# Decoder layer with relative-position attention, slot-attention rounds and block-quantised feed-forward

A Trainium2 kernel in raw Bass, and a series of changes to it. Each change is traced through the code, then its result is given.

The kernel runs its stages in turn: attention, residual join and layer norm, gated slot-attention rounds, then a feed-forward stage over 16 blocks of 112 tokens. In the feed-forward stage each engine but the sync engine runs its own stream of `step(b)` calls, driven by `by_pairs`, which peels leading steps, loops over pairs and finishes with four peeled steps. The tensor engine transposes and multiplies into PSUM, the scalar engine evacuates and applies SiLU, and the vector engine does the layer norms, the gating product and most of each quantisation. The Pool engine finishes the quantisations and takes powers, while the sync engine stores the results. Most buffers are doubled by block parity `u`, and explicit semaphore counts order writers and readers on different engines.

## The inputs

The reference program's inputs, by name, type and shape:

~~~text
x: float32 [16, 112, 256]
ctx_1024: float32 [16, 375, 256]
L0_attn_Wq: float32 [256, 256]
L0_attn_bq: float32 [256]
L0_attn_Wk: float32 [256, 256]
L0_attn_bk: float32 [256]
L0_attn_Wv: float32 [256, 256]
L0_attn_bv: float32 [256]
L0_attn_Wo: float32 [256, 256]
L0_attn_bo: float32 [256]
L0_attn_relpos_table: float32 [128, 256]
L0_attn_ln_gamma: float32 [256]
L0_attn_ln_beta: float32 [256]
L0_attn_Wrk: float32 [256, 256]
L0_attn_brk: float32 [256]
L0_attn_Wrq: float32 [256, 256]
L0_attn_brq: float32 [256]
L0_xattn_Wq: float32 [256, 256]
L0_xattn_Wk: float32 [256, 256]
L0_xattn_Wv: float32 [256, 256]
L0_xattn_gru_wih: float32 [768, 256]
L0_xattn_gru_whh: float32 [768, 256]
L0_xattn_gru_bih: float32 [768]
L0_xattn_gru_bhh: float32 [768]
L0_xattn_slot_norm_w: float32 [256]
L0_xattn_input_norm_w: float32 [256]
L0_ffn_w_gate: float32 [704, 256]
L0_ffn_w_up: float32 [704, 256]
L0_ffn_w_down: float32 [256, 704]
~~~

## The kernel

This version passes the check below. Parts that the changes do not touch are left out, as marked.

~~~python
from contextlib import ExitStack
import concourse.bass as bass
from concourse import mybir
F32 = mybir.dt.float32
I32 = mybir.dt.int32
ALU = mybir.AluOpType
ACT = mybir.ActivationFunctionType
AX = mybir.AxisListType
P = 128
B, S, D = 16, 112, 256
NH, HD, WIN = 16, 16, 128
M_CTX = 375
I_FF = 704
T = B * S
KT = D // P
HH = NH // 2
BH = B * HH
LN_EPS = 1e-5
NEG = -1.0e30
def decoder_kernel(nc, a, out, debug=None):
    with ExitStack() as ctx:
        ident = ctx.enter_context(nc.sbuf_tensor("ident", [P, P], F32))
        x_tok = ctx.enter_context(nc.sbuf_tensor("x_tok", [S, B, D], F32))
# ... lines 24 to 26 left out
        x_T = ctx.enter_context(nc.sbuf_tensor("x_T1", [P, KT, T], F32))
        w_gu = ctx.enter_context(nc.sbuf_tensor("w_gu", [WR, 2 * WT, D], F32))
        w_dn = ctx.enter_context(nc.sbuf_tensor("w_dn", [P, KT, I_FF], F32))
# ... lines 30 to 35 left out
        feed_forward(nc, ident, x_tok, x_T, w_gu, w_dn, out)
def after(eng, sem, count):
    if not (isinstance(count, int) and count <= 0):
        eng.wait_ge(sem, count)
def wait_apart(eng, settled, sem, count):
    if isinstance(count, int):
        after(eng, sem, count)
    else:
        count = eng.to_reg(count)
        eng.wait_ge(*settled)
        eng.wait_ge(sem, count)
def steps(eng, n, body, head=1, tail=0):
    for i in range(head):
        body(i)
    with eng.Fori(head, n - tail) as i:
        body(i)
    for i in range(n - tail, n):
        body(i)
def by_pairs(eng, step):
    for b in range(6):
        step(b, b % 2)
    with eng.Fori(3, B // 2 - 2) as n:
        step(2 * n, 0)
        step(2 * n + 1, 1)
    for b in range(B - 4, B):
        step(b, b % 2)
def exists(b):
    return not isinstance(b, int) or 0 <= b < B
BLK = 16
QK = 8
EXPONENT = 0x7F800000
SHRINK = 1.0 - 2.0 ** -23
MAGIC = 1.5 * 2.0 ** 22
WR = 88
WT = I_FF // WR
# ... lines 71 to 73 left out
        self.amax = sb(name + "_amax", [parts, self.nb])
        self.scale = sb(name + "_scale", [parts, self.nb])
        self.inv = sb(name + "_inv", [parts, self.nb])
        self.y = sb(name + "_y", [parts, n])
        self.m = sb(name + "_m", [parts, n])
def blocks(t):
    return t.rearrange("p (n k) -> p n k", k=BLK)
def over(t, parts, nb):
    return t[:, :].unsqueeze(2).broadcast_to([parts, nb, BLK])
def quantise(eng, q, src, done, count, i, before=None):
    if i:
        eng.wait_ge(before or done, count)
    if i == 0:
        ins = eng.tensor_reduce(q.amax[:, :], blocks(src), AX.X, ALU.max, apply_absolute_value=True)
    elif i == 1:
        ins = eng.tensor_scalar(q.scale[:, :], q.amax[:, :], 1.0 / 6.0, 1e-12, ALU.mult, ALU.max)
    elif i == 2:
        ins = eng.reciprocal(q.inv[:, :], q.scale[:, :])
    elif i == 3:
        ins = eng.scalar_tensor_tensor(out=blocks(q.y[:, :]), in0=blocks(src), scalar=SHRINK, in1=over(q.inv, q.parts, q.nb),
                                       op0=ALU.mult, op1=ALU.mult)
    elif i == 4:
        ins = eng.tensor_scalar(q.m[:, :].bitcast(I32), q.y[:, :].bitcast(I32), EXPONENT, None, ALU.bitwise_and)
    elif i == 5:
        ins = eng.tensor_scalar(q.m[:, :], q.m[:, :], 1.0, MAGIC, ALU.max, ALU.mult)
    elif i == 6:
        ins = eng.tensor_tensor(q.y[:, :], q.y[:, :], q.m[:, :], ALU.add)
    else:
        ins = eng.tensor_tensor(q.y[:, :], q.y[:, :], q.m[:, :], ALU.subtract)
    ins.then_inc(done, 1)
def row(v, parts):
    return v.rearrange("(o n) -> o n", o=1).broadcast_to([parts, v.shape[0]])
def dump(nc, out, t):
    with nc.semaphore("dump_sem") as s, nc.Block() as block:
        @block.sync
        def _(sp):
            sp.dma_start(out.rearrange("b s d -> s b d"), t[:, :, :]).then_inc(s, 16)
            sp.wait_ge(s, 16)
def project_and_attend(nc, a, ident, o_tok):
    with ExitStack() as ctx:
        def sb(name, shape, dt=F32):
            return ctx.enter_context(nc.sbuf_tensor(name, shape, dt))
        def sem(name):
            return ctx.enter_context(nc.semaphore(name))
        q_scr = nc.dram_tensor("q_scratch", [4, P, T], F32, kind="Internal").ap()
# ... lines 119 to 124 left out
def project(nc, a, ident, qk_T, v_tok, rel_T, head_mask, q_scr):
    PAIR = 2 * S
    NP = B // 2
    with ExitStack() as ctx:
        def sb(name, shape, dt=F32):
            return ctx.enter_context(nc.sbuf_tensor(name, shape, dt))
        def ps(name, shape):
            return ctx.enter_context(nc.psum_tensor(name, shape, F32))
        def sem(name):
            return ctx.enter_context(nc.semaphore(name))
# ... lines 135 to 172 left out
        def _(sp):
            def load(i, slot):
                sp.dma_start(x_in[:, slot], a["x"][bass.ds(2 * i, 2)].rearrange("b s d -> s b d")).then_inc(s_x[slot], 16)
            def store(i):
                sp.wait_ge(s_qke, i + 1)
                sp.dma_start(q_scr[:, :, bass.ds(i * PAIR, PAIR)].rearrange("k p t -> p k t"),
                             qk_T[:, :, bass.ds(i * PAIR, PAIR)]).then_inc(s_scr, 16)
            load(0, 0)
            load(1, 1)
            def two(n):
                for u in range(2):
                    sp.wait_ge(s_tr, 2 * n + u + 1)
                    load(2 * n + u + 2, u)
                    store(2 * n + u)
            steps(sp, NP // 2 - 1, two)
            store(NP - 2)
            store(NP - 1)
            sp.wait_ge(s_scr, 16 * NP)
        @block.gpsimd
        def _(pool):
            pool.memset(ident[:, :], 0.0).then_inc(s_id, 1)
            pool.memset(head_mask[:, :], 1.0).then_inc(s_mask, 1)
            pool.memset(half_neg[:, :], -0.5).then_inc(s_const, 1)
            pool.memset(v_tok[:, :, :, HD:HD + 1], 1.0).then_inc(s_const, 1)
            pool.memset(rel_T[:, :, :], 0.0).then_inc(s_const, 1)
            pool.wait_ge(s_id, 1)
            pool.affine_select(out=ident[:, :], in_=ident[:, :], compare_op=ALU.not_equal, fill=1.0,
                               base=0, pattern=[[-1, P]], channel_multiplier=1).then_inc(s_id, 1)
            pool.wait_ge(s_mask, 1)
            pool.affine_select(out=head_mask[:, :], in_=head_mask[:, :], compare_op=ALU.is_ge, fill=0.0,
                               base=0, pattern=[[-HD, HH]], channel_multiplier=1).then_inc(s_mask, 1)
            pool.wait_ge(s_mask, 2)
            pool.affine_select(out=head_mask[:, :], in_=head_mask[:, :], compare_op=ALU.is_ge, fill=0.0,
                               base=HD - 1, pattern=[[HD, HH]], channel_multiplier=-1).then_inc(s_mask, 1)
            pool.wait_ge(s_const, 1)
            pool.wait_ge(s_rel, 5)
            pool.tensor_tensor(rel_rs[:, :], rel_rs[:, :], half_neg[:, :], ALU.pow).then_inc(s_relp, 1)
# ... lines 210 to 241 left out
        def _(pe):
# ... lines 243 to 259 left out
            pe.wait_ge(s_w, 6 * 16)
            def turn(i, u, count):
                pe.wait_ge(s_x[u], 16 * count)
                after(pe, s_te, i - 1)
                for b in range(2):
# ... lines 265 to 292 left out
        def _(dve):
            dve.wait_ge(s_tab, 8 * 16)
            for t in range(2):
                dve.bn_stats(rel_stat[:, t], rel_tab[:, t]).then_inc(s_rel, 1)
            dve.wait_ge(s_rel, 2)
            for t in range(2):
                dve.bn_aggr(rel_mv[:, t], rel_stat[:, t]).then_inc(s_rel, 1)
            dve.wait_ge(s_rel, 4)
            dve.tensor_scalar(rel_rs[:, :], rel_mv[:, :, 1], LN_EPS, None, ALU.add).then_inc(s_rel, 1)
            dve.wait_ge(s_relp, 1)
            for t in range(2):
                dve.tensor_scalar(rel_tab[:, t], rel_tab[:, t], rel_mv[:, t, 0:1], rel_rs[:, t:t + 1],
                                  ALU.subtract, ALU.mult).then_inc(s_rel, 1)
            dve.wait_ge(s_rel, 7)
            dve.tensor_tensor(rel_tab[:, :, :], rel_tab[:, :, :], ln_gb[:, 0:1].broadcast_to([P, 2, D]), ALU.mult).then_inc(s_rel, 1)
            dve.wait_ge(s_rel, 8)
            dve.tensor_tensor(rel_e[:, :, :], rel_tab[:, :, :], ln_gb[:, 1:2].broadcast_to([P, 2, D]), ALU.add).then_inc(s_rel, 1)
            dve.wait_ge(s_w, 6 * 16)
            dve.wait_ge(s_const, 3)
            def pairs(i):
                dve.wait_ge(s_mm, i + 1)
                dve.tensor_tensor(qk_T[:, :, bass.ds(i * PAIR, PAIR)], qk_ps[:, :, 0:PAIR],
                                  qk_bias[:, :].unsqueeze(2).broadcast_to([P, 4, PAIR]), ALU.add).then_inc(s_qke, 1)
                dve.tensor_tensor(v_tok[:, bass.ds(2 * i, 2), :, 0:HD],
                                  v_ps[0:S, :, 0:D].rearrange("s b (h d) -> s b h d", h=NH),
                                  v_bias[:, :].rearrange("s (o h d) -> s o h d", o=1, h=NH).broadcast_to([S, 2, NH, HD]),
                                  ALU.add).then_inc(s_ve, 1)
            steps(dve, NP, pairs)
def attend(nc, ident, qk_T, v_tok, rel_T, head_mask, q_scr, o_tok):
    NB = 4
    NC = S // NB
    scale = 1.0 / float(3 * HD) ** 0.5
    with ExitStack() as ctx:
        def sb(name, shape, dt=F32):
            return ctx.enter_context(nc.sbuf_tensor(name, shape, dt))
        def ps(name, shape):
            return ctx.enter_context(nc.psum_tensor(name, shape, F32))
        def sem(name):
            return ctx.enter_context(nc.semaphore(name))
# ... lines 332 to 363 left out
        NT = B
        @block.vector
        def _(dve):
            def spreads(half, base, which):
                src = qk_T[:, 2 * which:2 * which + 2].rearrange("p f (b t) -> p f b t", b=B)[:, half]
                for c in range(NC):
# ... lines 370 to 385 left out
            def neg_max(t, u):
                dve.wait_ge(s_max, t + 1)
                after(dve, s_exp, t - 1)
                dve.tensor_scalar(neg_top[:, u], top[:, u], -scale, None, ALU.mult).then_inc(s_neg, 1)
            def norm(t, b, half, u):
                dve.wait_ge(s_pv, t + 1)
# ... lines 392 to 423 left out
        def _(act):
            def relative(base, dst, half):
                for c in range(NC):
                    g = base + c
                    act.wait_ge(s_rm, g + 1)
                    act.copy(dst[:, c * NB:(c + 1) * NB].rearrange("s n m -> s (n m)"), big[0:S, c % 4, :]).then_inc(s_re, 1)
            def expo(t, u):
                act.wait_ge(s_neg, t + 1)
                for h in range(HH):
                    ins = act.activation(soft[:, u, h], soft[:, u, h], ACT.Exp, scale=scale, bias=neg_top[:, u, h:h + 1])
                ins.then_inc(s_exp, 1)
            def evac(t, u):
                act.wait_ge(s_pt, t + 1)
                after(act, s_pv, t - 1)
                act.copy(prob_T[:, u].rearrange("s (k h) j -> s k (h j)", k=2), pt_ps[0:S, :, 0:4 * S]).then_inc(s_pte, 1)
            for half in range(2):
                t0 = half * NT
                if half:
                    act.wait_ge(s_add, t0)
                    act.wait_ge(s_stage, t0)
                relative(half * 2 * NC, p2c, half)
                relative(half * 2 * NC + NC, c2p, half)
                expo(t0, 0)
                expo(t0 + 1, 1)
                def two(n):
                    for u in range(2):
                        evac(t0 + 2 * n + u, u)
                        expo(t0 + 2 * n + 2 + u, u)
                steps(act, NT // 2 - 1, two)
                evac(t0 + NT - 2, 0)
                evac(t0 + NT - 1, 1)
        @block.gpsimd
        def _(pool):
            for u in range(2):
                for h in range(HH):
                    pool.tensor_copy(rhs[0:S, u, h], ident[0:S, 0:S]).then_inc(s_one, 1)
            def stage(t, b, u):
                wait_apart(pool, (s_one, 2 * HH), s_log, t - 1)
                pool.tensor_copy(lhs[0:S, u], c2p[:, :, bass.ds(b * HH, HH)].rearrange("s i h -> s h i")).then_inc(s_stage, 1)
            for half in range(2):
                for c in range(NC):
                    pool.wait_ge(s_re, half * 2 * NC + c + 1)
                    pool.affine_select(out=p2c[:, c * NB:(c + 1) * NB], in_=p2c[:, c * NB:(c + 1) * NB],
                                       compare_op=ALU.is_ge, fill=NEG, base=-NB * c,
                                       pattern=[[-1, NB], [0, BH]], channel_multiplier=1).then_inc(s_msk, 1)
                t0 = half * NT
                pool.wait_ge(s_re, (half + 1) * 2 * NC)
                def two(n):
                    for u in range(2):
                        stage(t0 + 2 * n + u, 2 * n + u, u)
                steps(pool, NT // 2, two)
        @block.sync
        def _(sp):
            def rows(t, b, half, u):
                after(sp, s_log, t - 1)
                for dst, f in ((lhs, half), (rhs, 2 + half)):
                    src = q_scr[f].rearrange("(h d) (b t) -> d h b t", d=HD, b=B)[:, :, b]
                    sp.dma_start(dst[S:P, u], src).then_inc(s_rows[u], 16)
            for half in range(2):
                def two(n):
                    for u in range(2):
                        rows(half * NT + 2 * n + u, 2 * n + u, half, u)
                steps(sp, NT // 2, two)
        @block.tensor
        def _(pe):
            def relative(base, which, half):
                for c in range(NC):
                    g = base + c
# ... lines 492 to 498 left out
                    mm.then_inc(s_rm, 1)
            def logits(t, u, count):
                pe.wait_ge(s_stage, t + 1)
                pe.wait_ge(s_rows[u], 32 * count)
                after(pe, s_add, t - 1)
                for h in range(HH):
# ... lines 505 to 546 left out
class SlotWeights:
    def __init__(self, nc, ctx):
        def sb(name, shape):
            return ctx.enter_context(nc.sbuf_tensor(name, shape, F32))
# ... lines 551 to 557 left out
def join_and_fold(nc, a, ident, x_tok, x_T, w):
    NG = 6
    with ExitStack() as ctx:
        def sb(name, shape, dt=F32):
            return ctx.enter_context(nc.sbuf_tensor(name, shape, dt))
        def ps(name, shape):
            return ctx.enter_context(nc.psum_tensor(name, shape, F32))
        def sem(name):
            return ctx.enter_context(nc.semaphore(name))
# ... lines 567 to 615 left out
        def _(sp):
            def load(b, u):
                sp.dma_start(x_in[:, u], a["x"][b]).then_inc(s_x[u], 16)
            load(0, 0)
            load(1, 1)
            sp.dma_start(wo[:, :, :], a["Wo"].rearrange("(k p) n -> p k n", p=P)).then_inc(s_w, 16)
            sp.dma_start(bo[:, :], row(a["bo"], S)).then_inc(s_w, 16)
            with sp.Fori(0, B // 2 - 1) as n:
                for u in range(2):
                    sp.wait_ge(s_ya, 2 * n + u + 1)
                    load(2 * n + u + 2, u)
        @block.gpsimd
        def _(pool):
            pool.memset(neg_half[:, :], -0.5).then_inc(s_c, 1)
            pool.memset(w.ones[:, :], 1.0).then_inc(s_c, 1)
            pool.wait_ge(s_c, 1)
            def stage(b, u):
                wait_apart(pool, (s_c, 2), s_ot, b - 1)
                pool.tensor_copy(o_st[:, u], x_tok[:, b]).then_inc(s_st, 1)
            def finish(b, u):
                pool.wait_ge(s_var, b + 1)
                pool.tensor_tensor(rs[:, u], rs[:, u], neg_half[:, :], ALU.pow).then_inc(s_rs, 1)
                wait_apart(pool, (s_c, 2), s_yn, b + 1)
                pool.tensor_copy(x_tok[:, b], y_n[:, u]).then_inc(s_cp, 1)
            stage(0, 0)
            def two(n, last=False):
                stage(2 * n + 1, 1)
                finish(2 * n, 0)
                if not last:
                    stage(2 * n + 2, 0)
                finish(2 * n + 1, 1)
            two(0)
            with pool.Fori(1, B // 2 - 1) as n:
                two(n)
            two(B // 2 - 1, last=True)
# ... lines 651 to 670 left out
            def one(b, u):
                act.wait_ge(s_ot, b + 1)
                after(act, s_y, b - 1)
                act.copy(o_T[:, u].rearrange("p k s -> p (k s)"), ot_ps[:, 0:KT * S]).then_inc(s_ote, 1)
# ... lines 675 to 689 left out
        def _(dve):
            dve.wait_ge(s_fw, 10 * 16)
            dve.tensor_tensor(w.b_rz[:, :], bih[:, 0:4], bhh[:, 0:4], ALU.add).then_inc(s_fb, 1)
            dve.tensor_scalar(w.b_hn[:, :], bhh[:, 4:6], 0.5, None, ALU.mult).then_inc(s_fb, 1)
            dve.tensor_copy(w.b_in[:, :], bih[:, 4:6]).then_inc(s_fb, 1)
            dve.wait_ge(s_fb, 1)
            dve.tensor_scalar(w.b_rz[:, :], w.b_rz[:, :], 0.5, None, ALU.mult).then_inc(s_fb, 1)
            for k in range(KT):
                dve.wait_ge(s_f, 7 + k)
                dve.scalar_tensor_tensor(out=w.scores[:, k], in0=f_ps[:, 2, 0:D], scalar=slot_w[:, k:k + 1],
                                         in1=in_row[:, :], op0=ALU.mult, op1=ALU.mult).then_inc(s_fe, 1)
            dve.wait_ge(s_w, 32)
            def xb(b, u, count):
                dve.wait_ge(s_x[u], 16 * count)
                dve.tensor_tensor(x_in[:, u], x_in[:, u], bo[:, :], ALU.add).then_inc(s_xb, 1)
            def norm(b, u):
# ... lines 706 to 712 left out
                dve.wait_ge(s_mv, b + 1)
                dve.tensor_scalar(rs[:, u], mv[:, u, 1:2], LN_EPS, None, ALU.add).then_inc(s_var, 1)
                dve.wait_ge(s_rs, b + 1)
                after(dve, s_yt, b - 1)
# ... lines 717 to 780 left out
def rounds(nc, a, ident, x_T, w, w_gu, w_dn):
    GB = 4
    G = B // GB
    GT = GB * S
    MT, MP = 3, M_CTX // 3
    CH = GB
    R = 3
    RMS_EPS = 1e-6
    with ExitStack() as ctx:
        def sb(name, shape, dt=F32):
            return ctx.enter_context(nc.sbuf_tensor(name, shape, dt))
        def ps(name, shape):
            return ctx.enter_context(nc.psum_tensor(name, shape, F32))
        def sem(name):
            return ctx.enter_context(nc.semaphore(name))
# ... lines 796 to 865 left out
        block = ctx.enter_context(nc.Block())
        def all_rounds(eng, one):
            with eng.Fori(0, G // 2) as gg:
                for c in range(2 * R):
                    one(6 * gg + c, 2 * gg + c // R, c // R, c % R)
        ctx_rows = a["ctx"].rearrange("b m d -> (b m) d")
        def h_of(g):
            return x_T[:, :, bass.ds(g * GT, GT)]
        @block.sync
        def _(sp):
            def load(g, v):
                sp.dma_start(cn[:, v], ctx_rows[bass.ds(g * GB * M_CTX, GB * M_CTX)].rearrange("(t m) d -> m t d", m=MP)).then_inc(s_ctx[v], 16)
            load(0, 0)
            for i, name in enumerate(("w_gate", "w_up")):
                sp.dma_start(w_gu[:, i * WT:(i + 1) * WT], a[name].rearrange("(t r) d -> r t d", r=WR)).then_inc(s_w, 16)
            sp.dma_start(w_dn[:, :, :], a["w_down"].rearrange("(k p) i -> p k i", p=P)).then_inc(s_w, 16)
            with sp.Fori(0, G // 2) as gg:
                for v in range(2):
                    wait_apart(sp, (s_k, 2), s_h, (2 * gg + v) * R * KT + KT)
                    load((2 * gg + 1) if v == 0 else 2 - 2 * gg, 1 - v)
        def chunk_tiles(v, k):
            return slice(k * CH, (k + 1) * CH)
        @block.gpsimd
        def _(pool):
            pool.memset(nhalf[:, :], -0.5).then_inc(s_k, 1)
            pool.memset(eps[:, :], D * RMS_EPS).then_inc(s_k, 1)
            pool.wait_ge(s_k, 2)
            def chunk(n, v, k, u):
                wait_apart(pool, (s_k, 2), s_csq, n + 1)
                pool.tensor_scalar(rstd[:, u], ssq[:, u], 1.0 / D, RMS_EPS, ALU.mult, ALU.add).then_inc(s_cvar, 1)
                pool.wait_ge(s_cvar, n + 1)
                pool.tensor_tensor(rstd[:, u], rstd[:, u], nhalf[:, :], ALU.pow).then_inc(s_crs, 1)
                pool.wait_ge(s_crs, n + 1)
                t = cn[:, v, chunk_tiles(v, k)]
                pool.tensor_tensor(t, t, rstd[:, u].unsqueeze(2).broadcast_to([MP, CH, D]), ALU.mult).then_inc(s_cn, 1)
            for k in range(R):
                chunk(k, 0, k, k % 2)
            all_rounds(pool, lambda rd, g, v, r: chunk(rd + 3, 1 - v, r, (3 * v + r + 1) % 2))
        @block.scalar
        def _(act):
            def chunk(n, v, k, u, count):
                act.wait_ge(s_ctx[v], 16 * count)
                after(act, s_crs, n - 1)
                wait_apart(act, (s_k, 2), s_csq, n)
                for i in range(CH):
                    ins = act.activation(junk[:, i], cn[:, v, k * CH + i], ACT.Square, accum_out=ssq[:, u, i:i + 1])
                ins.then_inc(s_csq, 1)
            def turned(n, v, k):
                for i in range(2):
# ... lines 915 to 922 left out
            def one(rd, g, v, r):
# ... lines 924 to 934 left out
                for b in range(GB):
                    act.wait_ge(s_nm, GB * rd + b + 1)
                    for j in range(MT):
                        ins = act.activation(ex[:, b % 2, j], ss[:, b % 2, j], ACT.Exp,
                                             bias=nmx[:, b % 2, j:j + 1], accum_out=sm[:, b % 2, j:j + 1])
                    ins.then_inc(s_ex, 1)
                for k in range(KT):
                    act.wait_ge(s_r, 2 * rd + k + 1)
# ... lines 943 to 957 left out
        @block.vector
        def _(dve):
            def weight_piece(rd, gg, c):
                if c < 4:
                    q, piece = q_gu, w_gu[:, bass.ds(WT * gg + 2 * c, 2)].rearrange("r t d -> r (t d)")
                else:
                    q, piece = q_dn, w_dn[:, gg, (c - 4) * (I_FF // 2):(c - 3) * (I_FF // 2)]
                dve.wait_ge(s_w, 3 * 16)
                for i in range(QK):
                    quantise(dve, q, piece, s_qw, (QK + 1) * rd + i, i)
                dve.wait_ge(s_qw, (QK + 1) * rd + QK)
                dve.tensor_tensor(blocks(piece), blocks(q.y[:, :]), over(q.scale, q.parts, q.nb), ALU.mult).then_inc(s_qw, 1)
            def one(rd, g, v, r, gg):
                h = h_of(g)
                dve.wait_ge(s_rt, rd + 1)
                dve.reciprocal(rsb[:, :], rt[:, :]).then_inc(s_rs, 1)
                def softmax(b):
                    n = GB * rd + b
                    u = b % 2
# ... lines 977 to 981 left out
                    dve.wait_ge(s_mx, n + 1)
                    dve.tensor_scalar(nmx[:, u], mx[:, u], -1.0, None, ALU.mult).then_inc(s_nm, 1)
                def attn(b):
                    n = GB * rd + b
# ... lines 986 to 990 left out
                def update(b):
                    n = GB * rd + b
                    u = b % 2
                    dve.wait_ge(s_up, n + 1)
                    dve.tensor_scalar(cs[:, u], u_ps[:, u, KT * S:(KT + 1) * S], RMS_EPS, None, ALU.add).then_inc(s_c1, 1)
                    dve.wait_ge(s_c1, n + 1)
                    dve.reciprocal(cs[:, u], cs[:, u]).then_inc(s_c2, 1)
# ... lines 998 to 1018 left out
                for k in range(KT):
                    dve.wait_ge(s_rh, 2 * rd + k + 1)
                    dve.wait_ge(s_xn, 2 * rd + k + 1)
                    dve.tensor_tensor(tn[:, k], gate[:, 3 if k == 0 else 0, 0:GT], tr[:, k], ALU.add).then_inc(s_xne, 1)
                for k in range(KT):
                    dve.wait_ge(s_n, 2 * rd + k + 1)
# ... lines 1025 to 1035 left out
        def _(pe):
# ... lines 1037 to 1052 left out
            def one(rd, g, v, r):
# ... lines 1054 to 1057 left out
                for k in range(KT):
                    pe.wait_ge(s_h, 2 * rd + k + 1)
                    for bank, weights, tile in ((1, w.scores, 0), (2, w.scores, 1), (3, w.gh, 4)):
                        mm = pe.matmul(gate[:, bank, 0:GT], weights[:, k, tile * P:(tile + 1) * P], h(k),
                                       start=(k == 0), stop=(k == KT - 1))
                        if k == KT - 1 and bank > 1:
                            mm.then_inc(s_q if bank == 2 else s_hn, 1)
                pe.wait_ge(s_sq, rd + 1)
                for k in range(KT):
# ... lines 1067 to 1109 left out
                gates(gate[:, 0], w.gx, 5, u, True, True).then_inc(s_xn, 1)
                for k in range(KT):
                    gates(sc[:, k], w.gx, 2 + k, u, False, True).then_inc(s_z, 1)
                turn(rd + 3, 1 - v, r)
            all_rounds(pe, one)
def feed_forward(nc, ident, x_tok, x_T, w_gu, w_dn, out):
    IT = -(-I_FF // P)
    LAST = I_FF - (IT - 1) * P
    N2 = 2 * I_FF
    X_STEPS, H_STEPS = QK - 2, QK - 1
    PIECES = [(0, 512), (512, 1024), (1024, N2)]
    with ExitStack() as ctx:
        def sb(name, shape, dt=F32):
            return ctx.enter_context(nc.sbuf_tensor(name, shape, dt))
        def ps(name, shape):
            return ctx.enter_context(nc.psum_tensor(name, shape, F32))
        def sem(name):
            return ctx.enter_context(nc.semaphore(name))
        wgu_T = sb("wgu_T", [P, KT, N2])
        wdn_T = sb("wdn_T", [P, IT, D])
        nhalf = sb("ffn_neg_half", [S, 1])
        qx = [Quant(sb, f"q_x{i}", S, D) for i in range(2)]
        qh = [Quant(sb, f"q_h{i}", S, I_FF) for i in range(2)]
        st = sb("slots_T_staged", [P, 2, KT, S])
        y2 = sb("y2", [S, 2, D])
# ... lines 1135 to 1139 left out
        sg = sb("silu_gate", [S, 2, I_FF])
        hh = sb("hidden", [S, 2, I_FF])
        hq = sb("hq", [S, 2, I_FF])
        hq_T = sb("hq_T", [P, 2, IT, S])
        y3 = sb("y3", [S, 2, D])
        stat3 = sb("stat3", [S, 2, 6])
        mv3 = sb("mv3", [S, 2, 2])
        rs3 = sb("rs3", [S, 2, 1])
        o_st = sb("out_staged", [S, 2, D])
        turn_ps = ps("turn_ps", [P, 512])
        s_ps, xq_ps = turn_ps[:, 0:D], turn_ps[:, D:D + KT * S]
        gu_ps = ps("gu_ps", [P, 3, 512])
        hq_ps = ps("hq_ps", [P, 2, 512])
        dn_ps = ps("dn_ps", [P, 2, 512])
        s_c = sem("ffn_constants")
        s_wt = sem("weights_transposed")
        s_we = sem("weights_T_ready")
        s_st = sem("slots_staged")
        s_ts = sem("slots_transposed")
        s_y2 = sem("y2_chain")
        s_v2 = sem("var2_ready")
        s_p2 = sem("rstd2_ready")
        s_x2 = sem("x2_ready")
        s_qx = sem("x_quant_chain")
        s_px = sem("x_quant_end")
        s_xq = sem("xq_ready")
        s_tx = sem("xq_transposed")
        s_xe = sem("xq_T_ready")
        s_gu = sem("gate_up_multiplied")
        s_sg = sem("silu_ready")
        s_hh = sem("hidden_ready")
        s_qh = sem("hidden_quant_chain")
        s_ph = sem("hidden_quant_end")
        s_hq = sem("hq_ready")
        s_th = sem("hq_transposed")
# ... lines 1175 to 1183 left out
        def _(sp):
            def two(n):
                for u in range(2):
                    b = 2 * n + u
                    sp.wait_ge(s_o, b + 1)
                    sp.dma_start(out[b], o_st[:, u]).then_inc(s_out[u], 16)
            with sp.Fori(0, B // 2) as n:
                two(n)
            for u in range(2):
                sp.wait_ge(s_out[u], 16 * (B // 2))
        @block.gpsimd
        def _(pool):
            pool.memset(nhalf[:, :], -0.5).then_inc(s_c, 1)
            pool.wait_ge(s_c, 1)
            def pow2(b, u):
                pool.wait_ge(s_v2, b + 1)
                pool.tensor_tensor(rs2[:, u], rs2[:, u], nhalf[:, :], ALU.pow).then_inc(s_p2, 1)
            def pow3(b, u):
                pool.wait_ge(s_v3, b + 1)
                pool.tensor_tensor(rs3[:, u], rs3[:, u], nhalf[:, :], ALU.pow).then_inc(s_p3, 1)
            def scale_x(b, u):
                quantise(pool, qx[u], None, s_px, X_STEPS * (b + 1), X_STEPS, before=s_qx)
                quantise(pool, qx[u], None, s_px, 2 * b + 1, X_STEPS + 1)
                pool.wait_ge(s_px, 2 * (b + 1))
                after(pool, s_tx, b - 1)
                pool.tensor_tensor(blocks(xq[:, u]), blocks(qx[u].y[:, :]), over(qx[u].scale, S, qx[u].nb), ALU.mult).then_inc(s_xq, 1)
            def scale_h(b, u):
                quantise(pool, qh[u], None, s_ph, H_STEPS * (b + 1), H_STEPS, before=s_qh)
                pool.wait_ge(s_ph, b + 1)
                after(pool, s_th, b - 1)
                pool.tensor_tensor(blocks(hq[:, u]), blocks(qh[u].y[:, :]), over(qh[u].scale, S, qh[u].nb), ALU.mult).then_inc(s_hq, 1)
            for b in range(2):
                pow2(b, b)
                scale_x(b, b)
            pow2(2, 0)
            def step(b, u):
                if exists(b + 2):
                    scale_x(b + 2, u)
                if exists(b + 3):
                    pow2(b + 3, 1 - u)
                if exists(b - 2):
                    pow3(b - 2, u)
                scale_h(b, u)
            by_pairs(pool, step)
            pow3(B - 2, 0)
            pow3(B - 1, 1)
        @block.scalar
        def _(act):
            def stage(b, u):
                wait_apart(act, (s_c, 1), s_ts, b - 1)
                act.copy(st[:, u], x_T[:, :, bass.ds(b * S, S)]).then_inc(s_st, 1)
            def xq_out(b, u):
                act.wait_ge(s_tx, b + 1)
                after(act, s_gu, b - 1)
                act.copy(xq_T[:, u].rearrange("p k s -> p (k s)"), xq_ps[:, 0:KT * S]).then_inc(s_xe, 1)
            def silu(b, u):
                act.wait_ge(s_gu, b + 1)
                after(act, s_hh, b - 1)
                act.activation(sg[:, u, 0:512], gu_ps[0:S, 0, :], ACT.Silu)
                act.activation(sg[:, u, 512:I_FF], gu_ps[0:S, 1, 0:I_FF - 512], ACT.Silu).then_inc(s_sg, 1)
            def hq_out(b, u):
                act.wait_ge(s_th, b + 1)
                after(act, s_dn, b - 1)
                act.copy(hq_T[:, u, 0:4].rearrange("p t s -> p (t s)"), hq_ps[:, 0, 0:4 * S])
                act.copy(hq_T[:, u, 4], hq_ps[:, 1, 0:S])
                act.copy(hq_T[0:LAST, u, 5], hq_ps[0:LAST, 1, S:2 * S]).then_inc(s_he, 1)
            stage(0, 0)
            stage(1, 1)
            for i in range(2):
                for k in range(KT):
                    for half in range(2):
                        n = (i * KT + k) * 2 + half
                        act.wait_ge(s_wt, n + 1)
                        act.copy(wgu_T[:, k, i * I_FF + half * 4 * WR:i * I_FF + (half + 1) * 4 * WR],
                                 hq_ps[:, half, 0:4 * WR]).then_inc(s_we, 1)
            for t in range(IT):
                h = P if t < IT - 1 else LAST
                act.wait_ge(s_wt, 8 + t + 1)
                act.copy(wdn_T[0:h, t], hq_ps[0:h, t % 2, 0:D]).then_inc(s_we, 1)
            xq_out(0, 0)
            stage(2, 0)
            def step(b, u):
                silu(b, u)
                if exists(b + 1):
                    xq_out(b + 1, 1 - u)
                if exists(b + 3):
                    stage(b + 3, 1 - u)
                if exists(b - 2):
                    hq_out(b - 2, u)
            by_pairs(act, step)
            hq_out(B - 2, 0)
            hq_out(B - 1, 1)
        @block.vector
        def _(dve):
            def start(i, b, u, s_in, y, sums, s_y, stat, mv, rs, s_v):
                if i == 0:
                    dve.wait_ge(s_in, b + 1)
                    dve.tensor_tensor(y[:, u], sums[0:S, 0:D], x_tok[:, b], ALU.add).then_inc(s_y, 1)
                elif i == 1:
                    dve.wait_ge(s_y, 3 * b + 1)
                    dve.bn_stats(stat[:, u], y[:, u]).then_inc(s_y, 1)
                elif i == 2:
                    wait_apart(dve, (s_ts, 1), s_y, 3 * b + 2)
                    dve.bn_aggr(mv[:, u], stat[:, u]).then_inc(s_y, 1)
                else:
                    dve.wait_ge(s_y, 3 * b + 3)
                    dve.tensor_scalar(rs[:, u], mv[:, u, 1:2], LN_EPS, None, ALU.add).then_inc(s_v, 1)
            def start2(i, b, u):
                start(i, b, u, s_ts, y2, s_ps, s_y2, stat2, mv2, rs2, s_v2)
            def start3(i, b, u):
                start(i, b, u, s_dn, y3, dn_ps[:, u], s_y3, stat3, mv3, rs3, s_v3)
            def end2(b, u):
                dve.wait_ge(s_p2, b + 1)
                dve.tensor_scalar(x_tok[:, b], y2[:, u], mv2[:, u, 0:1], rs2[:, u], ALU.subtract, ALU.mult).then_inc(s_x2, 1)
                wait_apart(dve, (s_ts, 1), s_x2, b + 1)
                after(dve, s_xq, b - 1)
            def quant_x(i, b, u):
                quantise(dve, qx[u], x_tok[:, b], s_qx, X_STEPS * b + i, i)
            def hidden(b, u):
                dve.wait_ge(s_sg, b + 1)
                dve.tensor_tensor(hh[:, u, 0:1024 - I_FF], sg[:, u, 0:1024 - I_FF], gu_ps[0:S, 1, I_FF - 512:512], ALU.mult)
                dve.tensor_tensor(hh[:, u, 1024 - I_FF:I_FF], sg[:, u, 1024 - I_FF:I_FF], gu_ps[0:S, 2, 0:N2 - 1024], ALU.mult).then_inc(s_hh, 1)
            def quant_h(i, b, u):
                if i == 0:
                    dve.wait_ge(s_hh, b + 1)
                    after(dve, s_hq, b - 1)
                quantise(dve, qh[u], hh[:, u], s_qh, H_STEPS * b + i, i)
            def end3(b, u):
                dve.wait_ge(s_p3, b + 1)
                if isinstance(b, int):
                    after(dve, s_out[u], 16 * (b // 2))
                else:
                    dve.wait_ge(s_out[u], (b - u) * 8)
                dve.tensor_scalar(o_st[:, u], y3[:, u], mv3[:, u, 0:1], rs3[:, u], ALU.subtract, ALU.mult).then_inc(s_o, 1)
            for b in range(2):
                for i in range(4):
                    start2(i, b, b)
                end2(b, b)
                for i in range(X_STEPS):
                    quant_x(i, b, b)
            for i in range(4):
                start2(i, 2, 0)
            def step(b, u):
                hidden(b, u)
                if exists(b + 2):
                    end2(b + 2, u)
                if exists(b - 3):
                    end3(b - 3, 1 - u)
                for i in range(QK):
                    if i < H_STEPS:
                        quant_h(i, b, u)
                    if exists(b + 2) and i < X_STEPS:
                        quant_x(i, b + 2, u)
                for i in range(4):
                    if exists(b + 3):
                        start2(i, b + 3, 1 - u)
                    if exists(b - 2):
                        start3(i, b - 2, u)
            by_pairs(dve, step)
            end3(B - 3, 1)
            for b in (B - 2, B - 1):
                for i in range(4):
                    start3(i, b, b % 2)
                end3(b, b % 2)
        @block.tensor
        def _(pe):
            def turn_s(b, u):
                pe.wait_ge(s_st, b + 1)
                if isinstance(b, int) and b < 2:
                    after(pe, s_y2, b)
                else:
                    pe.wait_ge(s_xe, b - 1)
                for k in range(KT):
                    mm = pe.transpose(s_ps[0:S, k * P:(k + 1) * P], st[:, u, k], ident[:, :])
                mm.then_inc(s_ts, 1)
            def turn_x(b, u):
                pe.wait_ge(s_xq, b + 1)
                pe.wait_ge(s_y2, 3 * min(b + 1, B - 1) + 1 if isinstance(b, int) else 3 * b + 4)
                for k in range(KT):
                    mm = pe.transpose(xq_ps[:, k * S:(k + 1) * S], xq[:, u, k * P:(k + 1) * P], ident[0:S, 0:S])
                mm.then_inc(s_tx, 1)
            def gate_up(b, u):
                pe.wait_ge(s_xe, b + 1)
                after(pe, s_hh, b)
                for i, (lo, hi) in enumerate(PIECES):
                    for k in range(KT):
                        mm = pe.matmul(gu_ps[0:S, i, 0:hi - lo], xq_T[:, u, k], wgu_T[:, k, lo:hi], start=(k == 0), stop=(k == KT - 1))
                mm.then_inc(s_gu, 1)
            def turn_h(b, u):
                pe.wait_ge(s_hq, b + 1)
                after(pe, s_he, b)
                for t in range(IT):
                    h = P if t < IT - 1 else LAST
                    mm = pe.transpose(hq_ps[0:h, t // 4, (t % 4) * S:(t % 4 + 1) * S], hq[:, u, t * P:t * P + h], ident[0:S, 0:S])
                mm.then_inc(s_th, 1)
            def down(b, u):
                pe.wait_ge(s_he, b + 1)
                after(pe, s_y3, 3 * (b - 2) + 1 if exists(b - 2) else 0)
                for t in range(IT):
                    h = P if t < IT - 1 else LAST
                    mm = pe.matmul(dn_ps[0:S, u, 0:D], hq_T[0:h, u, t], wdn_T[0:h, t], start=(t == 0), stop=(t == IT - 1))
                mm.then_inc(s_dn, 1)
            turn_s(0, 0)
            for i in range(2):
                for k in range(KT):
                    for half in range(2):
                        n = (i * KT + k) * 2 + half
                        after(pe, s_we, n - 1)
                        for t in range(4):
                            mm = pe.transpose(hq_ps[:, half, t * WR:(t + 1) * WR],
                                              w_gu[:, i * WT + half * 4 + t, k * P:(k + 1) * P], ident[0:WR, 0:WR])
                        mm.then_inc(s_wt, 1)
            for t in range(IT):
                h = P if t < IT - 1 else LAST
                pe.wait_ge(s_we, 8 + t - 1)
                for k in range(KT):
                    mm = pe.transpose(hq_ps[0:h, t % 2, k * P:(k + 1) * P], w_dn[:, k, t * P:t * P + h], ident[:, :])
                mm.then_inc(s_wt, 1)
            turn_s(1, 1)
            pe.wait_ge(s_we, 8 + IT)
            turn_x(0, 0)
            def step(b, u):
                if exists(b + 2):
                    turn_s(b + 2, u)
                if exists(b - 3):
                    down(b - 3, 1 - u)
                gate_up(b, u)
                if exists(b + 1):
                    turn_x(b + 1, 1 - u)
                if exists(b - 2):
                    turn_h(b - 2, u)
            by_pairs(pe, step)
            down(B - 3, 1)
            turn_h(B - 2, 0)
            down(B - 2, 0)
            turn_h(B - 1, 1)
            down(B - 1, 1)
_NAMES = {"x": "x", "ctx": "ctx_1024", "relpos": "L0_attn_relpos_table",
          "w_gate": "L0_ffn_w_gate", "w_up": "L0_ffn_w_up", "w_down": "L0_ffn_w_down"}
_NAMES |= {n: f"L0_attn_{n}" for n in ("Wq", "Wk", "Wv", "Wo", "bq", "bk", "bv", "bo", "ln_gamma", "ln_beta",
                                       "Wrk", "brk", "Wrq", "brq")}
_NAMES |= {"x" + n: f"L0_xattn_{n}" for n in ("Wq", "Wk", "Wv", "gru_wih", "gru_whh", "gru_bih", "gru_bhh",
                                              "slot_norm_w", "input_norm_w")}
_COLUMNS = ("bq", "bk", "brk", "brq", "xgru_bih", "xgru_bhh", "xslot_norm_w", "xinput_norm_w")
def kernel(**inputs):
    import numpy as _np
    import concourse.bacc as _bacc
    from concourse import mybir as _mybir
    from concourse.bass_utils import run_bass_kernel_spmd as _run
    given = {short: _np.ascontiguousarray(inputs[name]) for short, name in _NAMES.items()}
# ... lines 1434 to 1439 left out
    a = {name: nc.dram_tensor(f"in_{name}_dram", v.shape, _mybir.dt.from_np(v.dtype), kind="ExternalInput").ap()
         for name, v in given.items()}
    out = nc.dram_tensor("out_0_dram", (B, S, D), _mybir.dt.float32, kind="ExternalOutput").ap()
# ... lines 1443 to 1446 left out
~~~

## The check

Each version is built for the chip and then run in the instruction-level simulator with its race detector on. The run must end, and the outputs must be finite and agree with the reference within bounds. A version can fail by a data race (a PSUM bank conflict among them), a semaphore race, a deadlock, NaN or inf, wrong values, a read of memory that it has not written, or a refusal by the build. The simulator fills memory that was never written with NaN and refuses most reads of bytes that still belong to an earlier tile.

## Change 1, to the kernel above

~~~diff
--- before.py
+++ after.py
@@ -1146,10 +1146,10 @@
         mv3 = sb("mv3", [S, 2, 2])
         rs3 = sb("rs3", [S, 2, 1])
         o_st = sb("out_staged", [S, 2, D])
-        turn_ps = ps("turn_ps", [P, 512])
-        s_ps, xq_ps = turn_ps[:, 0:D], turn_ps[:, D:D + KT * S]
+        s_ps = ps("slots_ps", [P, 512])
         gu_ps = ps("gu_ps", [P, 3, 512])
         hq_ps = ps("hq_ps", [P, 2, 512])
+        xq_ps = hq_ps[:, 1, 2 * S:2 * S + KT * S]
         dn_ps = ps("dn_ps", [P, 2, 512])
         s_c = sem("ffn_constants")
         s_wt = sem("weights_transposed")
@@ -1217,13 +1217,13 @@
                 scale_x(b, b)
             pow2(2, 0)
             def step(b, u):
-                if exists(b + 2):
-                    scale_x(b + 2, u)
+                scale_h(b, u)
                 if exists(b + 3):
                     pow2(b + 3, 1 - u)
                 if exists(b - 2):
                     pow3(b - 2, u)
-                scale_h(b, u)
+                if exists(b + 2):
+                    scale_x(b + 2, u)
             by_pairs(pool, step)
             pow3(B - 2, 0)
             pow3(B - 1, 1)
@@ -1264,14 +1264,13 @@
             stage(2, 0)
             def step(b, u):
                 silu(b, u)
+                if exists(b + 3):
+                    stage(b + 3, 1 - u)
+                if exists(b - 1):
+                    hq_out(b - 1, 1 - u)
                 if exists(b + 1):
                     xq_out(b + 1, 1 - u)
-                if exists(b + 3):
-                    stage(b + 3, 1 - u)
-                if exists(b - 2):
-                    hq_out(b - 2, u)
             by_pairs(act, step)
-            hq_out(B - 2, 0)
             hq_out(B - 1, 1)
         @block.vector
         def _(dve):
@@ -1349,16 +1348,13 @@
         def _(pe):
             def turn_s(b, u):
                 pe.wait_ge(s_st, b + 1)
-                if isinstance(b, int) and b < 2:
-                    after(pe, s_y2, b)
-                else:
-                    pe.wait_ge(s_xe, b - 1)
+                after(pe, s_y2, 3 * (b - 1) + 1 if not isinstance(b, int) or b else 0)
                 for k in range(KT):
                     mm = pe.transpose(s_ps[0:S, k * P:(k + 1) * P], st[:, u, k], ident[:, :])
                 mm.then_inc(s_ts, 1)
             def turn_x(b, u):
                 pe.wait_ge(s_xq, b + 1)
-                pe.wait_ge(s_y2, 3 * min(b + 1, B - 1) + 1 if isinstance(b, int) else 3 * b + 4)
+                after(pe, s_xe, b)
                 for k in range(KT):
                     mm = pe.transpose(xq_ps[:, k * S:(k + 1) * S], xq[:, u, k * P:(k + 1) * P], ident[0:S, 0:S])
                 mm.then_inc(s_tx, 1)
@@ -1403,19 +1399,15 @@
             pe.wait_ge(s_we, 8 + IT)
             turn_x(0, 0)
             def step(b, u):
+                gate_up(b, u)
                 if exists(b + 2):
                     turn_s(b + 2, u)
-                if exists(b - 3):
-                    down(b - 3, 1 - u)
-                gate_up(b, u)
+                if exists(b - 1):
+                    turn_h(b - 1, 1 - u)
+                    down(b - 1, 1 - u)
                 if exists(b + 1):
                     turn_x(b + 1, 1 - u)
-                if exists(b - 2):
-                    turn_h(b - 2, u)
             by_pairs(pe, step)
-            down(B - 3, 1)
-            turn_h(B - 2, 0)
-            down(B - 2, 0)
             turn_h(B - 1, 1)
             down(B - 1, 1)
 _NAMES = {"x": "x", "ctx": "ctx_1024", "relpos": "L0_attn_relpos_table",
~~~

The change moves `xq_ps` from a bank shared with `s_ps` into bank 1 of `hq_ps`, resets the waits of `turn_s` and `turn_x`, and reorders `step` on three engines. Two things are to be checked: whether `turn_x` and `turn_h` write that bank only after `hq_out` and `xq_out` have read it, and whether the new orders of `step` leave no cycle of waits.

`xq_ps` covers columns 224 to 447 of bank 1, and `turn_h` writes columns 0 to 223 there. The Trainium skill's page "PSUM — Partial Sum Buffer" counts two engines in one bank and quadrant as a collision even at disjoint columns. In the tensor engine's `step(b)`, `gate_up(b)` waits for `s_xe` at b + 1, so `xq_out(b)` has read before `turn_h(b - 1)` writes. `down(b - 1)` waits for `s_he` at b, so `hq_out(b - 1)` has read before `turn_x(b + 1)` writes. `pe.wait_ge(s_we, 8 + IT)` clears the weight copies first. The bank alternates safely.

The scalar `step(b)` needs `gate_up(b)`, then `turn_s(b + 1)` from one step back, then `turn_h(b - 1)`, then `turn_x(b + 1)`; the tensor engine has issued `turn_s(b + 1)` already and issues the other three in that order. `down(b - 1)` needs `hq_out(b - 1)`, which waits on nothing behind `down`, and the first step of `start3` for block b - 3, which needs `down(b - 3)` and, ahead of it on the vector engine, `turn_s(b + 2)`. `turn_x(b + 1)` needs `scale_x(b + 1)`, which follows `pow2(b + 2)`, hence `start2` of block b + 2, hence `turn_s(b + 2)`, issued earlier in the same tensor step. `pow3(b - 3)`, also ahead of `scale_x(b + 1)`, needs that same `start3`. `turn_h(b - 1)` needs `scale_h(b - 1)`, ahead of that `pow2`, and an `s_he` count that `down(b - 2)` has already awaited. No circle forms.

Verdict: it passes the check.

Result: the version passed the check.

## Change 2, on top of change 1

~~~diff
--- before.py
+++ after.py
@@ -52,9 +52,9 @@
     for i in range(n - tail, n):
         body(i)
 def by_pairs(eng, step):
-    for b in range(6):
+    for b in range(4):
         step(b, b % 2)
-    with eng.Fori(3, B // 2 - 2) as n:
+    with eng.Fori(2, B // 2 - 2) as n:
         step(2 * n, 0)
         step(2 * n + 1, 1)
     for b in range(B - 4, B):
@@ -1399,15 +1399,19 @@
             pe.wait_ge(s_we, 8 + IT)
             turn_x(0, 0)
             def step(b, u):
-                gate_up(b, u)
                 if exists(b + 2):
                     turn_s(b + 2, u)
-                if exists(b - 1):
-                    turn_h(b - 1, 1 - u)
-                    down(b - 1, 1 - u)
+                if exists(b - 3):
+                    down(b - 3, 1 - u)
+                gate_up(b, u)
                 if exists(b + 1):
                     turn_x(b + 1, 1 - u)
+                if exists(b - 2):
+                    turn_h(b - 2, u)
             by_pairs(pe, step)
+            down(B - 3, 1)
+            turn_h(B - 2, 0)
+            down(B - 2, 0)
             turn_h(B - 1, 1)
             down(B - 1, 1)
 _NAMES = {"x": "x", "ctx": "ctx_1024", "relpos": "L0_attn_relpos_table",
~~~

The change peels four steps in `by_pairs` instead of six and reorders the tensor engine's `step`, so that `turn_h` and `down` trail by two and three. Two things are to be checked: whether `hq_out(b - 1)`, placed before `xq_out(b + 1)`, gets its `turn_h` without waiting on a later `gate_up`, and whether the `s_y3` count in `down` is valid from the first looped step.

In the scalar engine's `step(1)` the calls run `silu(1)`, `stage(4)`, `hq_out(0)`, `xq_out(2)`. `hq_out(0)` waits for `s_th` at 1, which only `turn_h(0)` can add. The tensor engine now calls `turn_h(b - 2, u)`, so `turn_h(0)` stands last in its `step(2)`, behind `gate_up(2)`. `gate_up(2)` waits for `s_xe` at 3. `xq_out(0)` and `xq_out(1)` have brought it to 2, and the third increment belongs to `xq_out(2)`.

The scalar engine therefore stands at `hq_out(0)` with `s_th` at 0, and the tensor engine at `gate_up(2)` with `s_xe` at 2. Each missing increment lies behind the other engine's wait, so the circle closes.

At b = 4, `down(b - 3, 1 - u)` forms 3 * (1 - 2) + 1 = -2. `exists` is true for a register and `after` filters only integers, so a negative count reaches the wait. Also, `turn_h(b - 2)` follows `turn_x(b + 1)` into bank 1 without awaiting `xq_out(b + 1)`. Both defects lie beyond the blocked `gate_up(2)` and are never reached.

Verdict: it deadlocks.

Result: the version deadlocked.

~~~text
DeadlockException: Deadlock detected!
simulate(): machine quiescent with 12 timeline(s) still parked — deadlock:
  Core 0: ACT waits for PE, PE waits for ACT.
  The program has branches, so an instruction said to be still to come may never run.
  Core 0: ACT is stuck at I-6405 (TensorCopy, kernel.py:1247): hq_transposed (Sem220) is 0 and must be >= 1. PE I-7341 (Matmult, kernel.py:1373) would add 1, but comes 15 instructions after I-7324, where PE is stuck; 9 more instructions would add to it.
  Core 0: PE is stuck at I-7324 (EventSemaphore, just before kernel.py:1366): xq_T_ready (Sem213) is 2 and must be >= 3. ACT I-6410 (TensorCopy, kernel.py:1238) would add 1, but comes 4 instructions after I-6405, where ACT is stuck; 7 more instructions would add to it.
  Core 0: SP is stuck at I-7801 (FusedRegOps, just before kernel.py:1189): 
~~~

## Change 3, on top of change 1

~~~diff
--- before.py
+++ after.py
@@ -52,9 +52,9 @@
     for i in range(n - tail, n):
         body(i)
 def by_pairs(eng, step):
-    for b in range(6):
+    for b in range(4):
         step(b, b % 2)
-    with eng.Fori(3, B // 2 - 2) as n:
+    with eng.Fori(2, B // 2 - 2) as n:
         step(2 * n, 0)
         step(2 * n + 1, 1)
     for b in range(B - 4, B):
@@ -1264,13 +1264,14 @@
             stage(2, 0)
             def step(b, u):
                 silu(b, u)
+                if exists(b + 1):
+                    xq_out(b + 1, 1 - u)
                 if exists(b + 3):
                     stage(b + 3, 1 - u)
-                if exists(b - 1):
-                    hq_out(b - 1, 1 - u)
-                if exists(b + 1):
-                    xq_out(b + 1, 1 - u)
+                if exists(b - 2):
+                    hq_out(b - 2, u)
             by_pairs(act, step)
+            hq_out(B - 2, 0)
             hq_out(B - 1, 1)
         @block.vector
         def _(dve):
~~~

The change peels four steps in `by_pairs` and reorders the scalar engine's `step`, with `xq_out(b + 1)` right after `silu(b)` and `hq_out(b - 2)` last. Two things are to be checked: whether bank 1 of `hq_ps` is never written by `turn_x` or `turn_h` while `hq_out` or `xq_out` reads it, and whether `down(b - 1)` gets its `s_he` count without needing `turn_x(b + 1)` first.

`turn_h(b - 1)` and `turn_x(b + 1)` are the two writers of bank 1 in the tensor engine's `step(b)`. `gate_up(b)` stands ahead of `turn_h(b - 1)` and waits for `s_xe` at b + 1, so `xq_out(b)` has read. `down(b - 1)` stands ahead of `turn_x(b + 1)` and waits for `s_he` at b, so `hq_out(b - 1)` has read. The bank is never written under a reader.

In `step(1)` the tensor engine passes `gate_up(1)`, `turn_s(3)` and `turn_h(0)`, then `down(0)` waits for `s_he` at 1. That increment comes from `hq_out(0)`, which `hq_out(b - 2, u)` now places last in the scalar engine's `step(2)`.

The scalar engine is then in `step(1)`: past `silu(1)` it calls `xq_out(2)`, which waits for `s_tx` at 3. `turn_x(0)` and `turn_x(1)` have made 2, and `turn_x(2)` stands behind `down(0)`. So `down(0)` waits for `hq_out(0)`, which waits behind `xq_out(2)`, which waits for `turn_x(2)`, which waits behind `down(0)`. Neither engine can move.

Verdict: it deadlocks.

Result: the version deadlocked.

~~~text
DeadlockException: Deadlock detected!
simulate(): machine quiescent with 39 timeline(s) still parked — deadlock:
  core 0 I-6197: parked on SemWait { wait: SyncWait { sync_type: semaphore, id: 206, ant_name: Some("var2_ready"), wait_mode: sem_ge_imm, wait_value: Some(5), wait_reg: None }, receive_overhead_ns: 35 }
  core 0 I-6199: parked on DeviceAcquire { device: Engine { engine: Pool, component: WAIT_STAGE }, role: OTHER, parts: DeviceParts { mask: 65535, mode: 0 } }
  core 0 I-6201: parked on DeviceAcquire { device: Engine { engine: Pool, component: WAIT_STAGE }, role: OTHER, parts: DeviceParts { mask: 65535, mode: 0 } }
  core 0 I-6203: parked on DeviceAcquire { device: Engine { engine: Pool, component: WAIT_STAGE }, role: OTHER, parts: DeviceParts { mask: 65535, mode: 0 } }
[cut]
~~~

## Change 4, on top of change 1

~~~diff
--- before.py
+++ after.py
@@ -52,9 +52,9 @@
     for i in range(n - tail, n):
         body(i)
 def by_pairs(eng, step):
-    for b in range(6):
+    for b in range(4):
         step(b, b % 2)
-    with eng.Fori(3, B // 2 - 2) as n:
+    with eng.Fori(2, B // 2 - 2) as n:
         step(2 * n, 0)
         step(2 * n + 1, 1)
     for b in range(B - 4, B):
@@ -1202,14 +1202,15 @@
                 pool.wait_ge(s_v3, b + 1)
                 pool.tensor_tensor(rs3[:, u], rs3[:, u], nhalf[:, :], ALU.pow).then_inc(s_p3, 1)
             def scale_x(b, u):
-                quantise(pool, qx[u], None, s_px, X_STEPS * (b + 1), X_STEPS, before=s_qx)
-                quantise(pool, qx[u], None, s_px, 2 * b + 1, X_STEPS + 1)
-                pool.wait_ge(s_px, 2 * (b + 1))
+                for i in range(X_STEPS, QK):
+                    quantise(pool, qx[u], None, s_qx, QK * b, i)
+                pool.wait_ge(s_qx, QK * (b + 1))
                 after(pool, s_tx, b - 1)
                 pool.tensor_tensor(blocks(xq[:, u]), blocks(qx[u].y[:, :]), over(qx[u].scale, S, qx[u].nb), ALU.mult).then_inc(s_xq, 1)
             def scale_h(b, u):
-                quantise(pool, qh[u], None, s_ph, H_STEPS * (b + 1), H_STEPS, before=s_qh)
-                pool.wait_ge(s_ph, b + 1)
+                for i in range(H_STEPS, QK):
+                    quantise(pool, qh[u], None, s_qh, QK * b, i)
+                pool.wait_ge(s_qh, QK * (b + 1))
                 after(pool, s_th, b - 1)
                 pool.tensor_tensor(blocks(hq[:, u]), blocks(qh[u].y[:, :]), over(qh[u].scale, S, qh[u].nb), ALU.mult).then_inc(s_hq, 1)
             for b in range(2):
~~~

The change peels four steps in `by_pairs` and has `scale_x` and `scale_h` wait on and increment `s_qx` and `s_qh`. Two things are to be checked: whether the count `QK * b` passed to `quantise` holds each pool step until the preceding step of that block is done, and whether the vector engine's `X_STEPS * b + i` and `H_STEPS * b + i` counts match semaphores two engines now increment.

`quantise` is unchanged: for nonzero `i` it runs `eng.wait_ge(before or done, count)`, with no `i` added to the count. The Pool loop passes `s_qx` and `QK * b`, so for block 0 steps 6 and 7 both wait for `s_qx` at 0, which holds at once. `scale_x(0, 0)` follows `pow2(0, 0)`. The vector engine's `end2(0, 0)` needs `s_p2` at 1, which that same `pow2` adds, and quantisation steps 0, 1 and 2 must then complete one after another before step 3 writes `qx[0].y`. The Pool's next instruction, `q.y + q.m`, is held by nothing. It reads `qx[0].y`, bytes this function has not yet written and which the check refuses. A chip would add stale bytes.

The vector engine still counts `X_STEPS * b + i`, while `s_qx` now gains 8 per block. For block 1, step 1 waits for 7 although block 0 alone reaches 8, so it no longer proves step 0 done; `s_qh` has the same mismatch, 7 per block against 8. That second fault needs block 1, and the Pool's read belongs to block 0.

Verdict: it reads memory that it has not written, or goes out of bounds.

Result: the version read memory that it had not written, or went out of bounds.

~~~text
RuntimeError: Attempt to read data for sbuf tensor q_x0_y (id: 109) accessed memory that's potentially conflicting with
  - ctx_rows (line 791, 
~~~

## Change 5, on top of change 1

This one passes the check and is taken as given; a later change starts from it.

~~~diff
--- before.py
+++ after.py
@@ -52,9 +52,9 @@
     for i in range(n - tail, n):
         body(i)
 def by_pairs(eng, step):
-    for b in range(6):
+    for b in range(4):
         step(b, b % 2)
-    with eng.Fori(3, B // 2 - 2) as n:
+    with eng.Fori(2, B // 2 - 2) as n:
         step(2 * n, 0)
         step(2 * n + 1, 1)
     for b in range(B - 4, B):
~~~

## Change 6, on top of change 5

~~~diff
--- before.py
+++ after.py
@@ -80,9 +80,9 @@
     return t.rearrange("p (n k) -> p n k", k=BLK)
 def over(t, parts, nb):
     return t[:, :].unsqueeze(2).broadcast_to([parts, nb, BLK])
-def quantise(eng, q, src, done, count, i, before=None):
+def quantise(eng, q, src, chain, base, i):
     if i:
-        eng.wait_ge(before or done, count)
+        eng.wait_ge(chain, base + i)
     if i == 0:
         ins = eng.tensor_reduce(q.amax[:, :], blocks(src), AX.X, ALU.max, apply_absolute_value=True)
     elif i == 1:
@@ -100,7 +100,7 @@
         ins = eng.tensor_tensor(q.y[:, :], q.y[:, :], q.m[:, :], ALU.add)
     else:
         ins = eng.tensor_tensor(q.y[:, :], q.y[:, :], q.m[:, :], ALU.subtract)
-    ins.then_inc(done, 1)
+    ins.then_inc(chain, 1)
 def row(v, parts):
     return v.rearrange("(o n) -> o n", o=1).broadcast_to([parts, v.shape[0]])
 def dump(nc, out, t):
@@ -964,7 +964,7 @@
                     q, piece = q_dn, w_dn[:, gg, (c - 4) * (I_FF // 2):(c - 3) * (I_FF // 2)]
                 dve.wait_ge(s_w, 3 * 16)
                 for i in range(QK):
-                    quantise(dve, q, piece, s_qw, (QK + 1) * rd + i, i)
+                    quantise(dve, q, piece, s_qw, (QK + 1) * rd, i)
                 dve.wait_ge(s_qw, (QK + 1) * rd + QK)
                 dve.tensor_tensor(blocks(piece), blocks(q.y[:, :]), over(q.scale, q.parts, q.nb), ALU.mult).then_inc(s_qw, 1)
             def one(rd, g, v, r, gg):
@@ -1116,7 +1116,7 @@
     IT = -(-I_FF // P)
     LAST = I_FF - (IT - 1) * P
     N2 = 2 * I_FF
-    X_STEPS, H_STEPS = QK - 2, QK - 1
+    X_STEPS, H_STEPS = 6, 7
     PIECES = [(0, 512), (512, 1024), (1024, N2)]
     with ExitStack() as ctx:
         def sb(name, shape, dt=F32):
@@ -1161,7 +1161,6 @@
         s_p2 = sem("rstd2_ready")
         s_x2 = sem("x2_ready")
         s_qx = sem("x_quant_chain")
-        s_px = sem("x_quant_end")
         s_xq = sem("xq_ready")
         s_tx = sem("xq_transposed")
         s_xe = sem("xq_T_ready")
@@ -1202,14 +1201,15 @@
                 pool.wait_ge(s_v3, b + 1)
                 pool.tensor_tensor(rs3[:, u], rs3[:, u], nhalf[:, :], ALU.pow).then_inc(s_p3, 1)
             def scale_x(b, u):
-                quantise(pool, qx[u], None, s_px, X_STEPS * (b + 1), X_STEPS, before=s_qx)
-                quantise(pool, qx[u], None, s_px, 2 * b + 1, X_STEPS + 1)
-                pool.wait_ge(s_px, 2 * (b + 1))
+                for i in range(X_STEPS, QK):
+                    quantise(pool, qx[u], None, s_qx, QK * b, i)
+                pool.wait_ge(s_qx, QK * (b + 1))
                 after(pool, s_tx, b - 1)
                 pool.tensor_tensor(blocks(xq[:, u]), blocks(qx[u].y[:, :]), over(qx[u].scale, S, qx[u].nb), ALU.mult).then_inc(s_xq, 1)
             def scale_h(b, u):
-                quantise(pool, qh[u], None, s_ph, H_STEPS * (b + 1), H_STEPS, before=s_qh)
-                pool.wait_ge(s_ph, b + 1)
+                for i in range(H_STEPS, QK):
+                    quantise(pool, qh[u], None, s_qh, QK * b, i)
+                pool.wait_ge(s_qh, QK * (b + 1))
                 after(pool, s_th, b - 1)
                 pool.tensor_tensor(blocks(hq[:, u]), blocks(qh[u].y[:, :]), over(qh[u].scale, S, qh[u].nb), ALU.mult).then_inc(s_hq, 1)
             for b in range(2):
@@ -1297,7 +1297,7 @@
                 wait_apart(dve, (s_ts, 1), s_x2, b + 1)
                 after(dve, s_xq, b - 1)
             def quant_x(i, b, u):
-                quantise(dve, qx[u], x_tok[:, b], s_qx, X_STEPS * b + i, i)
+                quantise(dve, qx[u], x_tok[:, b], s_qx, QK * b, i)
             def hidden(b, u):
                 dve.wait_ge(s_sg, b + 1)
                 dve.tensor_tensor(hh[:, u, 0:1024 - I_FF], sg[:, u, 0:1024 - I_FF], gu_ps[0:S, 1, I_FF - 512:512], ALU.mult)
@@ -1306,7 +1306,7 @@
                 if i == 0:
                     dve.wait_ge(s_hh, b + 1)
                     after(dve, s_hq, b - 1)
-                quantise(dve, qh[u], hh[:, u], s_qh, H_STEPS * b + i, i)
+                quantise(dve, qh[u], hh[:, u], s_qh, QK * b, i)
             def end3(b, u):
                 dve.wait_ge(s_p3, b + 1)
                 if isinstance(b, int):
~~~

The change gives `quantise` a base count and puts the vector and pool steps of each quantisation on one semaphore, `s_qx` or `s_qh`, with `s_px` removed. Two things are to be checked: whether `quant_h` of a block increments `s_qh` only after `scale_h` of the block before has made its increments, and whether `quant_x` and `scale_x` keep that same order on `s_qx`.

`scale_h(b)` ends its chain with `pool.wait_ge(s_qh, QK * (b + 1))` and stands ahead of `pow2(b + 3)` and `pow3(b - 2)` in the Pool's `step(b)`. The vector engine's `step(b + 1)` calls `end2(b + 3)`, or in its last two steps relies on `end3(b - 2)`, before `quant_h` of block b + 1. Those wait for that `pow2` or `pow3`, so all eight increments of block b are in and `s_qh` keeps its order.

On `s_qx` the order differs. The Pool's `step(0)` runs `scale_h(0)`, `pow2(3, 1)`, then `scale_x(2, 0)`. Step 0 of `quant_x` for block 3 has no wait on `s_qx`; `end2(3, 1)` ahead of it needs `s_p2` at 4, `s_x2` at 4 and `s_xq` at 2. None of these includes `scale_x(2, 0)`.

Blocks 0 and 1 leave `s_qx` at 16, and the vector engine's six steps of block 2 make 22. Pool step 6 adds one, and Pool step 7 waits for 16 + 7 = 23 to know that step 6 is done. Block 3's first vector step can add one at the same time, so 23 can arrive from either engine and prove nothing about `qx[0].y`.

Verdict: it fails with a semaphore race.

Result: the version failed with a semaphore race.

~~~text
SemaphoreRace: Pool (I-6188) waits for semaphore $209 x_quant_chain >= 23, which can be met by Pool (I-6186) (incremented it to 23) and also by DVE (I-6660) (incremented it to 24): on hardware the wait may pass after either.
~~~

## Change 7, to the kernel above

~~~diff
--- before.py
+++ after.py
@@ -1337,22 +1337,18 @@
                 for i in range(4):
                     if exists(b + 3):
                         start2(i, b + 3, 1 - u)
-                    if exists(b - 2):
-                        start3(i, b - 2, u)
+                    if exists(b - 1):
+                        start3(i, b - 1, 1 - u)
             by_pairs(dve, step)
-            end3(B - 3, 1)
-            for b in (B - 2, B - 1):
-                for i in range(4):
-                    start3(i, b, b % 2)
-                end3(b, b % 2)
+            end3(B - 2, 0)
+            for i in range(4):
+                start3(i, B - 1, 1)
+            end3(B - 1, 1)
         @block.tensor
         def _(pe):
             def turn_s(b, u):
                 pe.wait_ge(s_st, b + 1)
-                if isinstance(b, int) and b < 2:
-                    after(pe, s_y2, b)
-                else:
-                    pe.wait_ge(s_xe, b - 1)
+                after(pe, s_y2, 3 * (b - 1) + 1 if not isinstance(b, int) or b else 0)
                 for k in range(KT):
                     mm = pe.transpose(s_ps[0:S, k * P:(k + 1) * P], st[:, u, k], ident[:, :])
                 mm.then_inc(s_ts, 1)
~~~

The change runs `start3` one block behind `step` instead of two, rewrites the vector engine's closing calls, and makes `turn_s` wait, besides `s_st`, on `s_y2` alone. Two things are to be checked: whether `turn_s` writes `turn_ps` only when `xq_out` is not reading that bank, and whether `end3` runs once for every block so that `s_o` reaches each count the sync engine awaits.

When `turn_s(b + 2)` runs in the tensor engine's `step(b)`, the last user of `xq_ps` is `turn_x(b)`, read by `xq_out(b)`. `turn_s(b + 2)` still waits for `s_st` at b + 3, added by `stage(b + 2)`. The scalar engine calls `xq_out(b)` ahead of `stage(b + 2)` in `step(b - 1)`, and the Trainium skill's page "TensorE: Matmul & The Clock Gate" calls its queue strict FIFO. The columns are also disjoint, 0 to 255 against 256 to 479, though that alone would not prevent a collision. The first place holds.

In the vector engine's `step`, `end3(b - 3, 1 - u)` covers blocks 0 to 12 as b goes from 3 to 15. The closing calls are `end3(B - 2, 0)` and `end3(B - 1, 1)`, blocks 14 and 15. Block 13 has no `end3`, so `s_o` gains 13 + 2 = 15.

The sync engine's store of block 13 waits for 14, which block 14's `end3` satisfies, and so copies block 11's rows from `o_st[:, 1]`. That wrong output is never compared: block 14 passes at 15, and block 15 waits for `s_o` at 16, which nothing remaining can add.

Verdict: it deadlocks.

Result: the version deadlocked.

~~~text
DeadlockException: Deadlock detected!
simulate(): machine quiescent with 5 timeline(s) still parked — deadlock:
  The program has branches, so an instruction said to be still to come may never run.
  Core 0: SP is stuck at I-8032 (FusedRegOps, just before kernel.py:1189): out_ready (Sem226) is 15 and must be >= 16. Everything found on this core that adds to it has run; DVE I-7380 (TensorScalarPtr, kernel.py:1317) is the last in program order.
  Core 0: PL is stuck at I-7878 (EventSemaphore, just after kernel.py:1203): barrier_Pool_Activation_PE_DVE_SP_gather (Sem96) is 3 and must be >= 4. SP I-7875 (Drain) would add 1, but comes 6 instructions after I-8032, where SP is stuck.
[cut]
~~~
